# A change to a kernel

A Trainium2 kernel in Tile. Each change is traced through the code before it is run; then its result is given, and at the end why.

## The inputs

From the reference program:

~~~python
kernel_name = 'mk_prb_d2_jaxref_r8_5d6802'
~~~

The reference program's inputs, by name, type and shape:

~~~text
L0_attn_x: float32 [2, 512, 256]
L0_attn_rope_cache: float32 [512, 128]
L0_attn_position_ids: int32 [1, 512]
L0_attn_W_qkvz: float32 [256, 12288]
L0_attn_W_ba: float32 [256, 64]
L0_attn_conv_w: float32 [8192, 4]
L0_attn_dt_bias: float32 [32]
L0_attn_A_log: float32 [32]
L0_attn_norm_w: float32 [128]
L0_attn_W_out: float32 [4096, 256]
L0_ffn_w_gate_up: float32 [2048, 256]
L0_ffn_w_proj: float32 [256, 1024]
L1_attn_w_q: float32 [256, 256]
L1_attn_w_k: float32 [256, 64]
L1_attn_w_v: float32 [256, 64]
L1_attn_w_o: float32 [256, 256]
L1_attn_attn_norm_w: float32 [256]
L1_attn_moe_norm_w: float32 [256]
L1_attn_gate_w: float32 [256, 8]
L1_attn_w1: float32 [8, 256, 128]
L1_attn_w3: float32 [8, 256, 128]
L1_attn_w2: float32 [8, 128, 256]
L1_ffn_w1: float32 [1024, 256]
L1_ffn_b1: float32 [1024]
L1_ffn_w2: float32 [256, 1024]
L1_ffn_b2: float32 [256]
~~~

## The kernel

This version passes the check below. Parts that the changes do not touch are left out, as marked.

~~~python
import math
from contextlib import ExitStack, nullcontext
import numpy as np
import concourse.bass as bass
import concourse.tile as tile
from concourse import mybir
from concourse._compat import with_exitstack
F32 = mybir.dt.float32
F32R = mybir.dt.float32r
BF16 = mybir.dt.bfloat16
AF = mybir.ActivationFunctionType
ALU = mybir.AluOpType
AX = mybir.AxisListType
PSUM = bass.MemoryType.PSUM
DRAM = bass.MemoryType.DRAM
P = 128
D = 256
KD = D // P
B = 2
T = 512
N = B * T
HK = 16
HV = 32
NC = T // P
FF0 = 1024
FF1 = 1024
NH = 16
HD = 16
NE = 8
# ... lines 30 to 32 left out
def mm_group(nc, out, pairs):
    last = len(pairs) - 1
    for n, (lhsT, rhs) in enumerate(pairs):
        nc.tensor.matmul(out, lhsT, rhs, start=n == 0, stop=n == last)
def split(nc, hi, lo, src, hi_engine=None, lo_engine=None):
    if hi_engine is None or hi_engine is nc.scalar:
        nc.scalar.copy(hi, src)
    else:
        hi_engine.tensor_copy(hi, src)
    (lo_engine or nc.gpsimd).tensor_tensor(lo, src, hi.bitcast(F32), ALU.subtract)
def mm_split(nc, out, pairs, start=True, stop=True):
    steps = []
    for (ah, al), (bh, bl) in pairs:
        if bl is not None:
            steps.append((ah, bl))
        steps.append((ah, bh))
        if al is not None:
            steps.append((al, bh))
    last = len(steps) - 1
    for n, (lhsT, rhs) in enumerate(steps):
        nc.tensor.matmul(out, lhsT, rhs, start=start and n == 0, stop=stop and n == last)
def rsqrt(g, y, x):
    g.nc.gpsimd.tensor_tensor(y, x, g.half.to_broadcast(list(x.shape)), ALU.pow)
def token_layernorm(g, dst, src):
    nc = g.nc
    nt = src.shape[1]
    st = g.tmp.tile([P, nt, 6], F32, tag="bnst", name="bnst")
    mv = g.tmp.tile([P, nt, 2], F32, tag="bnmv", name="bnmv")
# ... lines 61 to 63 left out
    r = g.tmp.tile([P, nt], F32, tag="bnr", name="bnr")
# ... lines 65 to 68 left out
    return mv[:, :, 1], r
def channels(g, src, outs, tag="tr", seqs=range(B)):
    nc = g.nc
    for b in seqs:
        for k in range(KD):
            ps = g.psum(tag)
            for c in range(NC):
                nc.tensor.transpose(ps[:, c * P : (c + 1) * P], src[:, b * NC + c, k * P : (k + 1) * P], g.ident)
            outs(k, slice(b * T, (b + 1) * T), ps)
def ternary_groups(g, pool, wT, raw, width, kt):
    nc = g.nc
    for k in range(kt):
        for c0 in range(0, width, T):
            w = min(T, width - c0)
            c = slice(c0, c0 + w)
            def t(name):
                return pool.tile([P, T], BF16, tag=name, name=name)[:, :w]
# ... lines 86 to 98 left out
def ffn0(g, acc, xh, xl, w_gu, w_proj):
    nc, tc = g.nc, g.tc
    nf = FF0 // P
    with tc.tile_pool(name="f0w", bufs=1) as wp, tc.tile_pool(name="f0t", bufs=2) as tp:
        gu_raw = wp.tile([P, KD, 2 * FF0], F32, tag="gu_raw", name="gu_raw")
        pr_raw = wp.tile([P, nf, D], F32, tag="pr_raw", name="pr_raw")
        block = wp.tile([P, P], F32, tag="block", name="block")
        nc.sync.dma_start(out=block, in_=g.block)
        g.block64 = wp.tile([P, P], BF16, tag="blk", name="blk")
# ... lines 108 to 111 left out
        guT = wp.tile([P, KD, 2 * FF0], F32R, tag="guT", name="guT")
        prT = wp.tile([P, nf, D], F32R, tag="prT", name="prT")
        ternary_groups(g, tp, guT, gu_raw, 2 * FF0, KD)
        ternary_groups(g, tp, prT, pr_raw, D, nf)
        for b in range(B):
            t = slice(b * T, (b + 1) * T)
            hh = tp.tile([P, nf, T], F32R, tag="f0h", name="f0h", bufs=1)
            hl = tp.tile([P, nf, T], F32R, tag="f0l", name="f0l", bufs=1)
            tot = g.psum("lv")[0:1, :]
            for f in range(nf):
# ... lines 122 to 125 left out
                h = tp.tile([P, T], F32, tag="f0s", name="f0s")
                nc.scalar.activation(h, pg, AF.Silu)
                nc.vector.tensor_tensor(h, pu, h, ALU.mult)
                split(nc, hh[:, f, :], hl[:, f, :], h)
                sq = tp.tile([P, T], F32, tag="f0q", name="f0q")
                nc.scalar.activation(sq, h, AF.Square)
                nc.tensor.matmul(tot, g.ones[:, 0:1], sq, start=f == 0, stop=f == nf - 1)
            r = tp.tile([1, T], F32, tag="f0r", name="f0r")
# ... lines 134 to 137 left out
            rc = tp.tile([P, NC], F32, tag="f0c", name="f0c")
# ... lines 139 to 146 left out
def gates(g, pool, xh, xl, w_ba, dt_bias, a_log):
    nc, tc = g.nc, g.tc
    nt = B * NC
    def keep(name):
        return pool.tile([P, nt, HV], F32, tag=name, name=name)
    beta, ngc, neg, kd, el = keep("beta"), keep("ngc"), keep("neg"), keep("kd"), keep("el")
    rows = g.dram.tile([B, 2, HV, T], F32, tag="rows", name="rows")
    with tc.tile_pool(name="gt", bufs=1) as tp:
        def t(name):
            return tp.tile([P, nt, HV], F32, tag=name, name=name)
        wba = tp.tile([P, KD, 2 * HV], F32, tag="wba", name="wba")
        nc.sync.dma_start(out=wba, in_=w_ba.rearrange("(k p) n -> p k n", p=P))
        wh = tp.tile([P, KD, 2 * HV], F32R, tag="wbah", name="wbah")
        wl = tp.tile([P, KD, 2 * HV], F32R, tag="wbal", name="wbal")
        split(nc, wh, wl, wba, lo_engine=nc.vector)
        dtb = tp.tile([P, HV], F32, tag="dtb", name="dtb")
        nc.sync.dma_start(out=dtb, in_=dt_bias.partition_broadcast(P))
        na = tp.tile([P, HV], F32, tag="na", name="na")
# ... lines 165 to 173 left out
        upper = tp.tile([P, P], F32, tag="upper", name="upper")
        after = tp.tile([P, P], F32, tag="after", name="after")
        nc.sync.dma_start(out=upper, in_=g.upper)
        nc.sync.dma_start(out=after, in_=g.after)
        def heads(x):
            return x.rearrange("p t (g r) -> p t g r", r=2)
        nc.scalar.activation(heads(beta), bav[:, :, :, 0:2], AF.Exp, scale=-1.0)
        nc.vector.tensor_scalar(beta, beta, 1.0, None, op0=ALU.add)
        nc.vector.reciprocal(beta, beta)
        nc.vector.tensor_tensor(heads(lg), bav[:, :, :, 2:4], dtb.rearrange("p (g r) -> p g r", r=2).unsqueeze(1).to_broadcast([P, nt, HK, 2]), ALU.add)
        nc.vector.tensor_scalar(e, lg, -1.0, None, op0=ALU.mult)
        nc.vector.tensor_tensor(e, e, lg, ALU.min)
# ... lines 186 to 200 left out
        for b in range(B):
            for w, src in ((0, gc), (1, eg)):
                hc = tp.tile([P, HV, NC], F32, tag="hc", name="hc", bufs=2)
# ... lines 204 to 206 left out
                hr = tp.tile([P, P], F32, tag="hr", name="hr", bufs=2)
# ... lines 208 to 210 left out
def delta_rule(g, acc, xh, xl, w_qkvz, w_ba, conv_w, dt_bias, a_log, norm_w, w_out):
    nc, tc = g.nc, g.tc
    U = 2 * NC
    with ExitStack() as st:
        def pool(name, bufs):
            return st.enter_context(tc.tile_pool(name=name, bufs=bufs))
        wp, cp = pool("gw", 1), pool("gc", 1)
        beta, ngc, neg, kd, el, rows = gates(g, cp, xh, xl, w_ba, dt_bias, a_log)
        yp, up = pool("gy", 2), pool("gu", 1)
        conv = cp.tile([P, 64, 4], F32, tag="conv", name="conv")
        nc.sync.dma_start(out=conv, in_=conv_w)
        normw = cp.tile([P, 1], F32, tag="normw", name="normw")
# ... lines 223 to 225 left out
        for n in range(nxt):
            x = cp.tile([P, U, P], F32, tag=f"xt{n}", name=f"xt{n}")
            nc.gpsimd.memset(x, 0.0)
            xts.append(x)
        for n in range(2):
            x = cp.tile([P, U, 64], F32, tag=f"xb{n}", name=f"xb{n}")
            nc.gpsimd.memset(x, 0.0)
            xbs.append(x)
        last = []
        def table(out, in_, func, **kw):
            with ExitStack() as after:
                while last:
                    after.enter_context(tc.issue_after(last.pop()))
                last.append(nc.scalar.activation(out, in_, func, **kw).ins)
        ws = {}
        def load(name, c0, width, bufs):
            hi = wp.tile([P, KD, width], F32R, tag=f"{name}h", name=f"{name}h", bufs=bufs)
            lo = wp.tile([P, KD, width], F32R, tag=f"{name}l", name=f"{name}l", bufs=bufs)
            for c in range(0, width, 2 * P):
                raw = wp.tile([P, KD, 2 * P], F32, tag="raw", name="raw", bufs=2)
                nc.sync.dma_start(out=raw, in_=w_qkvz[:, c0 + c : c0 + c + 2 * P].rearrange("(k p) n -> p k n", p=P))
                split(nc, hi[:, :, c : c + 2 * P], lo[:, :, c : c + 2 * P], raw)
            ws[name] = hi, lo
        def convolved(name, group, b, dst):
            s = slice(b * T + group % 4 * P, b * T + (group % 4 + 1) * P)
            wh, wl = ws[name]
            ps = g.psum("mm")
            mm_split(nc, ps, [((xh[:, k, s], xl[:, k, s]), (wh[:, k, :], wl[:, k, :])) for k in range(KD)])
            tap = conv[:, group, :]
            nc.scalar.activation(dst, ps, AF.Identity, scale=tap[:, 3:4])
            for j in (1, 2, 3):
                nc.vector.scalar_tensor_tensor(dst[:, j:], ps[:, : T - j], tap[:, 3 - j : 4 - j], dst[:, j:], op0=ALU.mult, op1=ALU.add)
        class Seq:
            pass
        class Unit:
            pass
        def chunk_rows(src):
            ps = g.psum("tr").rearrange("p (c d) -> p c d", c=NC)
            for c in range(NC):
                nc.tensor.transpose(ps[:, c, :], src[:, c * P : (c + 1) * P], g.ident)
            return ps
        def squares(dst, ps):
            for c in range(NC):
                nc.scalar.activation(ps[:, c, :], ps[:, c, :], AF.Square, accum_out=dst[:, c : c + 1])
        def keys_pre(h):
            seqs = []
            for b in range(B):
                s = Seq()
                s.b, s.h = b, h
                s.k = yp.tile([P, T], F32, tag="k", name="k", bufs=8)
                convolved("wk", HK + h, b, s.k)
                seqs.append(s)
            return seqs
        def weights(h):
            if h + 1 < HK and (h + 1) % 4 == 0:
                load("wk", (HK // 4 + (h + 1) // 4) * 6 * P, T, 1)
            if h % 4 == 0:
                load("wq", h // 4 * 6 * P, T, 1)
            if h % 2 == 0:
                load("wv", (HK // 2 + h // 2) * 6 * P, T, 1)
            load("wz", h * 6 * P + T, 2 * P, 1)
        def keys_norm(h, seqs):
            for s in seqs:
                ps = chunk_rows(s.k)
                s.rows = yp.tile([P, NC, P], F32, tag="krows", name="krows", bufs=6)
                nc.scalar.copy(s.rows, ps)
                s.ss = up.tile([P, NC], F32, tag="kss", name="kss", bufs=4)
                squares(s.ss, ps)
        def keys_decay(h, seqs):
            for s in seqs:
                b = s.b
                cols = slice(b * NC, (b + 1) * NC)
                rk = up.tile([P, NC], F32, tag="rk", name="rk", bufs=2)
                r2 = up.tile([P, NC], F32, tag="r2", name="r2", bufs=2)
                s.rinv = up.tile([P, NC], F32, tag="rinv", name="rinv", bufs=4)
                nc.vector.tensor_scalar(s.ss, s.ss, 1e-6, None, op0=ALU.add)
                rsqrt(g, rk, s.ss)
                nc.vector.tensor_tensor(s.rinv, s.ss, rk, ALU.mult)
                nc.vector.tensor_tensor(r2, rk, rk, ALU.mult)
                s.c = up.tile([P, NC, 2], F32, tag="cc", name="cc", bufs=4)
                s.nc = up.tile([P, NC, 2], F32, tag="ncc", name="ncc", bufs=4)
                s.ckd = up.tile([P, NC, 2], F32, tag="ckd", name="ckd", bufs=4)
                vh = slice(2 * h, 2 * h + 2)
                nc.vector.tensor_tensor(s.c, beta[:, cols, vh], r2.unsqueeze(2).to_broadcast([P, NC, 2]), ALU.mult)
                nc.vector.tensor_scalar(s.nc, s.c, -1.0, None, op0=ALU.mult)
                nc.vector.tensor_tensor(s.ckd, s.c, kd[:, cols, vh], ALU.mult)
                s.units = []
                for r in range(2):
                    u = Unit()
                    u.s, u.r, u.vh = s, r, 2 * h + r
                    u.e = up.tile([P, NC, P], F32, tag="e", name="e", bufs=8)
                    nc.sync.dma_start(out=u.e.rearrange("p c i -> p (c i)"), in_=rows[b, 0, u.vh, :].partition_broadcast(P))
                    nc.gpsimd.affine_select(out=u.e, in_=u.e, pattern=[[0, NC], [1, P]], compare_op=ALU.is_ge, fill=-1e30, base=0, channel_multiplier=-1)
                    for c in range(NC):
                        table(u.e[:, c, :], u.e[:, c, :], AF.Exp, bias=ngc[:, b * NC + c, u.vh : u.vh + 1])
                    s.units.append(u)
                ps = g.psum("mm").rearrange("p (c i) -> p c i", c=NC)
                for c in range(NC):
                    kc = s.k[:, c * P : (c + 1) * P]
                    nc.tensor.matmul(ps[:, c, :], kc, kc, start=True, stop=True)
                s.nt = up.tile([P, U, P], F32, tag="nt", name="nt", bufs=2)
                for u in s.units:
                    for c in range(NC):
                        nc.scalar.activation(s.nt[:, u.r * NC + c, :], ps[:, c, :], AF.Identity, scale=s.nc[:, c, u.r : u.r + 1])
                    n = s.nt[:, u.r * NC : (u.r + 1) * NC, :]
                    nc.gpsimd.tensor_tensor(n, n, u.e, ALU.mult)
        def base_load(seqs):
            scr = g.dram.tile([B, U, 4, 32, 32], F32, tag="scr1", name="scr1", bufs=2)
            for s in seqs:
                for m in range(4):
                    d = slice(32 * m, 32 * m + 32)
                    nc.sync.dma_start(out=scr[s.b, :, m].rearrange("u j i -> j u i"), in_=s.nt[d, :, d])
            nb = up.tile([P, 32, 32], F32, tag="nb", name="nb", bufs=1)
            nc.sync.dma_start(out=nb.rearrange("p j i -> p (j i)"), in_=scr.rearrange("b u m j i -> (b u m) (j i)").unsqueeze(0).to_broadcast([2, 64, 1024]))
            return nb
        def base(nb, n):
            xc = up.tile([P, 16, 32], F32, tag="xc", name="xc", bufs=1)
            nc.sync.dma_start(out=xc.rearrange("p q i -> p (q i)"), in_=g.eyes)
            tmp = up.tile([P, 16, 32], F32, tag="xtmp", name="xtmp", bufs=1)
            eng = nc.gpsimd
            for j in range(31):
                nq, ni = j // 2 + 1, 31 - j
                t = tmp[:, :nq, :ni]
                eng.tensor_tensor(t, xc[:, :nq, j : j + 1].to_broadcast([P, nq, ni]), nb[:, j : j + 1, j + 1 :].to_broadcast([P, nq, ni]), ALU.mult)
                eng.tensor_tensor(xc[:, :nq, j + 1 :], xc[:, :nq, j + 1 :], t, ALU.add)
            scr = g.dram.tile([B, U, 4, 16, 2, 32], F32, tag="scr2", name="scr2", bufs=2)
            for two in range(2):
                nc.sync.dma_start(out=scr[:, :, :, :, two].rearrange("b u m q i -> (b u m) q i"), in_=xc[64 * two : 64 * two + 64])
            return scr
        def inverse(h, seqs, scr):
            for s in seqs:
                xt = xts[(2 * h + s.b) % nxt]
                x = xbs[s.b]
                for m in range(4):
                    d = slice(32 * m, 32 * m + 32)
                    nc.sync.dma_start(out=xt[d, :, d], in_=scr[s.b, :, m].rearrange("u q two i -> (q two) u i"))
                for m in range(3):
                    d = slice(32 * m, 32 * m + 32)
                    f = slice(32 * (m % 2), 32 * (m % 2) + 32)
                    nc.vector.transpose(x[d, :, f], xt[d, :, d])
                s.xt, s.x = xt, x
            for s in seqs:
                xt, x, nt = s.xt, s.x, s.nt
                s.a = up.tile([P, U, 32], F32, tag="a32", name="a32", bufs=2)
                s.ps = g.psum("lv").rearrange("p (w u i) -> p w u i", w=2, u=U)
                for d in (0, 64):
                    for u in range(U):
                        nc.tensor.matmul(s.ps[d + 32 : d + 64, 0, u, :], nt[d : d + 32, u, d + 32 : d + 64], x[d : d + 32, u, 0:32], start=True, stop=True)
                nc.scalar.copy(s.a[32:64], s.ps[32:64, 0])
                nc.vector.tensor_copy(s.a[96:128], s.ps[96:128, 0])
            for s in seqs:
                xt, x, a = s.xt, s.x, s.a
                for u in range(U):
                    nc.tensor.matmul(s.ps[32:64, 1, u, :], xt[32:64, u, 32:64], a[32:64, u, :], start=True, stop=True)
                for d in (0, 64):
                    for u in range(U):
                        nc.tensor.matmul(s.ps[d : d + 32, 1, u, :], a[d + 32 : d + 64, u, :], xt[d + 32 : d + 64, u, d + 32 : d + 64], start=True, stop=True)
                nc.vector.tensor_copy(x[32:64, :, 0:32], s.ps[32:64, 1])
                nc.scalar.copy(xt[0:32, :, 32:64], s.ps[0:32, 1])
                nc.scalar.copy(xt[64:96, :, 96:128], s.ps[64:96, 1])
            for s in seqs:
                s.a = up.tile([P, U, 64], F32, tag="a64", name="a64", bufs=2)
                s.ps = g.psum("lv").rearrange("p (u i) -> p u i", u=U)
                for u in range(U):
                    nc.tensor.matmul(s.ps[64:128, u, :], s.nt[0:64, u, 64:128], s.x[0:64, u, :], start=True, stop=True)
                nc.scalar.copy(s.a[64:128], s.ps[64:128])
            for s in seqs:
                for u in range(U):
                    nc.tensor.matmul(s.ps[0:64, u, :], s.a[64:128, u, :], s.xt[64:128, u, 64:128], start=True, stop=True)
                nc.vector.tensor_copy(s.xt[0:64, :, 64:128], s.ps[0:64])
        def queries(h, s):
            ps = g.psum("mm").rearrange("p (c i) -> p c i", c=NC)
            for c in range(NC):
                d = slice(c * P, (c + 1) * P)
                nc.tensor.matmul(ps[:, c, :], s.k[:, d], s.q[:, d], start=True, stop=True)
            for u in s.units:
                nc.vector.tensor_tensor(u.e, u.e, ps, ALU.mult)
            ps = chunk_rows(s.q)
            s.qs = up.tile([P, NC], F32, tag="qss", name="qss", bufs=4)
            squares(s.qs, ps)
        def values(u):
            ps = chunk_rows(u.v)
            u.vb = up.tile([P, NC, P], F32, tag="vb", name="vb", bufs=4)
            nc.vector.tensor_tensor(u.vb, ps, u.s.rinv.unsqueeze(2).to_broadcast([P, NC, P]), ALU.mult)
        def scan(s, c):
            t8 = s.b * NC + c
            d = slice(c * P, (c + 1) * P)
            def t2(name, bufs):
                return up.tile([P, 2, P], F32, tag=name, name=name, bufs=bufs)
            def ps4():
                return g.psum("sc").rearrange("p (w r i) -> p w r i", w=2, r=2)
            ps = ps4()
            if c:
                nc.tensor.matmul(ps[:, 0].rearrange("p r i -> p (r i)"), s.k[:, d], s.st.rearrange("p r i -> p (r i)"), start=True, stop=True)
                for u in s.units:
                    x = u.vb[:, c, :]
                    nc.vector.scalar_tensor_tensor(x, ps[:, 0, u.r], neg[:, t8, u.vh : u.vh + 1], x, op0=ALU.mult, op1=ALU.add)
            for u in s.units:
                nc.tensor.matmul(ps[:, 1, u.r], s.xt[:, u.r * NC + c, :], u.vb[:, c, :], start=True, stop=True)
            if c < NC - 1:
                v2 = t2("v2", 2)
                for u in s.units:
                    nc.scalar.activation(v2[:, u.r], ps[:, 1, u.r], AF.Identity, scale=s.ckd[:, c, u.r : u.r + 1])
            v1 = t2("v1", 2)
            for u in s.units:
                nc.scalar.activation(v1[:, u.r], ps[:, 1, u.r], AF.Identity, scale=s.c[:, c, u.r : u.r + 1])
            if c:
                qg = t2("qg", 4)
                nc.sync.dma_start(out=qg, in_=rows[s.b, 1, 2 * s.h : 2 * s.h + 2, d].unsqueeze(0).to_broadcast([P, 2, P]))
                nc.gpsimd.tensor_tensor(qg, qg, s.q[:, d].unsqueeze(1).to_broadcast([P, 2, P]), ALU.mult)
            ps = ps4()
            if c < NC - 1:
                nc.tensor.matmul(ps[:, 1].rearrange("p r i -> p (r i)"), s.rows[:, c, :], v2.rearrange("p r i -> p (r i)"), start=True, stop=True)
            for u in s.units:
                mm_group(nc, ps[:, 0, u.r], ([(s.st[:, u.r], qg[:, u.r])] if c else []) + [(v1[:, u.r], u.e[:, c, :])])
            if c < NC - 1:
                new = t2("st", 4)
                if c:
                    for u in s.units:
                        nc.vector.scalar_tensor_tensor(new[:, u.r], s.st[:, u.r], el[:, t8, u.vh : u.vh + 1], ps[:, 1, u.r], op0=ALU.mult, op1=ALU.add)
                else:
                    nc.vector.tensor_copy(new, ps[:, 1])
                s.st = new
            nc.vector.tensor_tensor(s.z[:, :, d], ps[:, 0], s.z[:, :, d], ALU.mult)
        def finish(h, seqs):
            tot = up.tile([P, B, 2, NC], F32, tag="tot", name="tot", bufs=2)
            for s in seqs:
                for u in s.units:
                    squares(tot[:, s.b, u.r, :], chunk_rows(u.z))
                e = up.tile([P, NC], F32, tag="qe", name="qe", bufs=2)
                nc.vector.tensor_scalar(e, s.qs, 1e-6 * P, 1e-12 * P, op0=ALU.mult, op1=ALU.add)
                nc.vector.scalar_tensor_tensor(tot[:, s.b], tot[:, s.b], 1.0 / P, e.unsqueeze(1).to_broadcast([P, 2, NC]), op0=ALU.mult, op1=ALU.add)
            return tot
        def project(h, seqs, tot):
            f = up.tile([P, B, 2, NC], F32, tag="ftok", name="ftok", bufs=2)
            flat = [x.rearrange("p b r c -> p (b r c)") for x in (f, tot)]
            rsqrt(g, *flat)
            return f
        def output(h, seqs, f):
            for s in seqs:
                for u in s.units:
                    for c2 in range(NC // 2):
                        po = g.psum("tr").rearrange("p (c d) -> p c d", c=2)
                        for c1 in range(2):
                            c = 2 * c2 + c1
                            nc.tensor.matmul(po[:, c1, :], u.z[:, c * P : (c + 1) * P], wo[h][:, u.r, :], start=True, stop=True)
                        for c1 in range(2):
                            c = 2 * c2 + c1
                            a = acc[:, s.b * NC + c, :]
                            nc.vector.scalar_tensor_tensor(a, po[:, c1, :], f[:, s.b, u.r, c : c + 1], a, op0=ALU.mult, op1=ALU.add)
        wo = {}
        def out_weights(h):
            w = yp.tile([P, 2, D], F32, tag="wo", name="wo", bufs=2)
            nc.sync.dma_start(out=w, in_=w_out[h])
            nc.vector.tensor_scalar(w, w, normw, None, op0=ALU.mult)
            wo[h] = w
        def keys(h, seqs):
            keys_norm(h, seqs)
            keys_decay(h, seqs)
            return base_load(seqs)
        load("wk", HK // 4 * 6 * P, T, 1)
        cur = keys_pre(0)
        weights(0)
        for s in cur:
            table(s.k, s.k, AF.Silu)
        scr = base(keys(0, cur), 0)
        inverse(0, cur, scr)
        for h in range(HK):
            more = h + 1 < HK
            if more:
                nxt_seqs = keys_pre(h + 1)
            for s in cur:
                s.q = yp.tile([P, T], F32, tag="q", name="q", bufs=4)
                convolved("wq", h, s.b, s.q)
                for u in s.units:
                    u.v = yp.tile([P, T], F32, tag="v", name="v", bufs=4)
                    convolved("wv", 2 * HK + u.vh, s.b, u.v)
            if more:
                for s in nxt_seqs:
                    table(s.k, s.k, AF.Silu)
            for s in cur:
                table(s.q, s.q, AF.Silu)
                for u in s.units:
                    table(u.v, u.v, AF.Silu)
            wh, wl = ws["wz"]
            for s in cur:
                t = slice(s.b * T, (s.b + 1) * T)
                s.z = yp.tile([P, 2, T], F32, tag="z", name="z", bufs=4)
                for u in s.units:
                    ps = g.psum("mm")
                    c = slice(u.r * P, (u.r + 1) * P)
                    mm_split(nc, ps, [((wh[:, k, c], wl[:, k, c]), (xh[:, k, t], xl[:, k, t])) for k in range(KD)])
                    u.z = s.z[:, u.r]
                    table(u.z, ps, AF.Silu)
            if more:
                weights(h + 1)
                nb = keys(h + 1, nxt_seqs)
            if h:
                f = project(h - 1, *done)
            out_weights(h)
            for s in cur:
                queries(h, s)
                for u in s.units:
                    values(u)
            if more:
                scr = base(nb, h + 1)
            for c in range(NC):
                for s in cur:
                    with tc.high_priority(1000):
                        scan(s, c)
            if h:
                output(h - 1, done[0], f)
            done = cur, finish(h, cur)
            if more:
                inverse(h + 1, nxt_seqs, scr)
                cur = nxt_seqs
        output(HK - 1, cur, project(HK - 1, *done))
def top2(g, pool, table, index, hm, gw):
    nc = g.nc
    nt = B * NC
    ps = g.psum("mm")[:, : nt * NE].rearrange("p (t e) -> p t e", e=NE)
    for i in range(nt):
        t = slice(i * P, (i + 1) * P)
        mm_split(nc, ps[:, i, :], [((hm[0][:, k, t], hm[1][:, k, t]), (gw[0][:, k, :], gw[1][:, k, :])) for k in range(KD)])
    def te(name):
        return pool.tile([P, nt, NE], F32, tag=name, name=name)
    def t1(name):
        return pool.tile([P, nt], F32, tag=name, name=name)
    def over(x):
        return x.unsqueeze(2).to_broadcast([P, nt, NE])
    p, m, s = te("gp"), t1("gm"), t1("gs")
    nc.vector.tensor_reduce(m, ps, AX.X, ALU.max)
    nc.vector.tensor_tensor(p, ps, over(m), ALU.subtract)
    table(p, p, AF.Exp)
    nc.vector.tensor_reduce(s, p, AX.X, ALU.add)
    nc.vector.reciprocal(s, s)
    nc.vector.tensor_tensor(p, p, over(s), ALU.mult)
    def best(name):
        v, at, one, first = t1(f"{name}v"), te(f"{name}a"), te(f"{name}o"), t1(f"{name}f")
        nc.vector.tensor_reduce(v, p, AX.X, ALU.max)
        nc.vector.tensor_tensor(at, p, over(v), ALU.is_equal)
        nc.vector.scalar_tensor_tensor(at, at, -100.0, index.unsqueeze(1).to_broadcast([P, nt, NE]), op0=ALU.mult, op1=ALU.add)
        nc.vector.tensor_reduce(first, at, AX.X, ALU.min)
        nc.vector.tensor_tensor(one, at, over(first), ALU.is_equal)
        return v, one
    v1, o1 = best("t")
    nc.vector.scalar_tensor_tensor(p, o1, -2.0, p, op0=ALU.mult, op1=ALU.add)
    v2, o2 = best("u")
    nc.vector.tensor_tensor(s, v1, v2, ALU.add)
    nc.vector.reciprocal(s, s)
    for v, o in ((v1, o1), (v2, o2)):
        nc.vector.tensor_tensor(v, v, s, ALU.mult)
        nc.vector.tensor_tensor(o, o, over(v), ALU.mult)
    c = pool.tile([P, NE, nt], F32, tag="gc", name="gcw")
    nc.vector.tensor_tensor(c.rearrange("p e t -> p t e"), o1, o2, ALU.add)
    pt = g.psum("mm")[: nt * NE, :P]
    nc.tensor.transpose(pt, c.rearrange("p e t -> p (e t)"), g.ident)
    cs = pool.tile([nt * NE, P], F32, tag="gcs", name="gcs")
    nc.vector.tensor_copy(cs, pt)
    rows = g.dram.tile([NE, N], F32, tag="erows", name="erows")
    nc.sync.dma_start(out=rows.rearrange("e (t p) -> (e t) p", p=P), in_=cs)
    return rows
def layer1(g, out, acc, a):
    nc, tc = g.nc, g.tc
    nt, nf = B * NC, FF1 // P
    with ExitStack() as st:
        def pool(name, bufs=1, stack=st, **kw):
            return stack.enter_context(tc.tile_pool(name=name, bufs=bufs, **kw))
        wp, cp, sp = pool("l1w"), pool("l1"), pool("l1s", 2)
        last = []
        def table(out, in_, func, **kw):
            with tc.issue_after(last.pop()) if last else nullcontext():
                last.append(nc.scalar.activation(out, in_, func, **kw).ins)
        def const(name):
            c = wp.tile([P, CONSTS[name].shape[1]], F32, tag=name, name=name)
            nc.sync.dma_start(out=c, in_=getattr(g, name))
            return c
        def column(name, src, k):
            c = wp.tile([P, k], F32, tag=name, name=name)
            nc.sync.dma_start(out=c, in_=src.rearrange("(k p) -> p k", p=P))
            return c
        def loaded(pool, name, src, shape):
            hi = pool.tile([P, *shape], F32R, tag=f"{name}h", name=f"{name}h")
            lo = pool.tile([P, *shape], F32R, tag=f"{name}l", name=f"{name}l")
            for n in range(shape[0]):
                raw = pool.tile([P, *shape[1:]], F32, tag=f"{name}r", name=f"{name}r", bufs=2)
                nc.sync.dma_start(out=raw, in_=src(n))
                split(nc, hi[:, n], lo[:, n], raw)
            return hi, lo
        def ternary_whole(dst, src, kt, width):
            n = kt * width
            raw = wp.tile([P, kt, width], F32, tag="x2", name="tw")
            nc.sync.dma_start(out=raw, in_=src.rearrange("(k p) n -> p k n", p=P))
            f = raw.rearrange("p a b -> p (a b)")
            ab = wp.tile([P, n], BF16, tag="twa", name="twa")
            s = sp.tile([P, 1], F32, tag="tws", name="tws")
# ... lines 622 to 624 left out
            hi = sp.tile([P, 1], F32, tag="twh", name="twh")
            lo = sp.tile([P, 1], F32, tag="twl", name="twl")
# ... lines 627 to 630 left out
        f1 = wp.tile([P, KD, FF1], F32R, tag="f1", name="f1")
        f2 = wp.tile([P, nf, D], F32R, tag="f2", name="f2")
        ternary_whole(f1, a["f1"], KD, FF1)
        ternary_whole(f2, a["f2"], nf, D)
        wqkv = wp.tile([P, KD, D + 8 * HD], F32, tag="wqkv", name="wqkv")
        nc.sync.dma_start(out=wqkv, in_=a["w_qkv"].rearrange("(k p) n -> p k n", p=P))
        anw = column("anw", a["anorm_w"], KD)
        wqh = wp.tile([P, KD, D + 8 * HD], F32R, tag="wqh", name="wqh")
        wql = wp.tile([P, KD, D + 8 * HD], F32R, tag="wql", name="wql")
# ... lines 640 to 645 left out
        b2s = wp.tile([P, D], F32, tag="b2s", name="b2s")
# ... lines 647 to 650 left out
        cmask = wp.tile([P, P], BF16, tag="cmask", name="cmask")
        nc.vector.tensor_copy(cmask, below)
        identb = wp.tile([P, P], BF16, tag="identb", name="identb")
        nc.vector.tensor_copy(identb, g.ident)
        xn = cp.tile([P, nt, D], F32, tag="xn1", name="xn1")
        xh = cp.tile([P, KD, N], F32R, tag="xh1", name="xh1")
        xl = cp.tile([P, KD, N], F32R, tag="xl1", name="xl1")
        at = st.enter_context(ExitStack())
        ap = pool("l1a", 1, at)
        qs = [ap.tile([P, NH // 2, T], F32R, tag=f"qs{b}", name=f"qs{b}") for b in range(B)]
        ks = [ap.tile([P, 2, 4, T], F32R, tag=f"ks{b}", name=f"ks{b}") for b in range(B)]
        v = ap.tile([P, nt, 4, 32], F32, tag="v", name="v")
# ... lines 663 to 670 left out
        for n in range(2):
            q3 = qp.tile([P, NH, 64], F32R, tag=f"q3{n}", name=f"q3{n}")
            k3 = qp.tile([P, 4, 2, 64], F32R, tag=f"k3{n}", name=f"k3{n}")
# ... lines 674 to 678 left out
        def normed(b):
# ... lines 680 to 683 left out
            r = sp.tile([P, NC], F32, tag="rms1", name="rms1")
# ... lines 685 to 688 left out
            ar = qp.tile([P, NC, 2, 8], F32, tag="ar", name="ar", bufs=2)
# ... lines 690 to 694 left out
        def qkv(b, c, r, ar):
# ... lines 696 to 703 left out
            xc = qp.tile([P, nh, 8, 2], F32, tag="xc", name="xc", bufs=2)
            xs = qp.tile([P, nh, 8, 2], F32, tag="xs", name="xs", bufs=2)
# ... lines 706 to 731 left out
        def ffn1(n):
            w = 2 * P
            t = slice(n * w, (n + 1) * w)
            hh = cp.tile([P, nf, w], F32R, tag="f1h", name="f1h")
            hl = cp.tile([P, nf, w], F32R, tag="f1l", name="f1l")
            for f in range(0, nf, 2):
                ps = g.psum("mm").rearrange("p (f t) -> p f t", f=2)
                h = sp.tile([P, 2, w], F32, tag="f1g", name="f1g")
# ... lines 740 to 742 left out
                for k2 in range(2):
                    table(h[:, k2, :], ps[:, k2, :], AF.Gelu, bias=b1s[:, f + k2 : f + k2 + 1])
                split(nc, hh[:, f : f + 2, :], hl[:, f : f + 2, :], h, hi_engine=nc.gpsimd, lo_engine=nc.vector)
            ps = g.psum("mm").rearrange("p (c d) -> p c d", c=2)
# ... lines 747 to 751 left out
        def maxima(b, kv):
            m = aq.tile([P, NC, 4], F32, tag="m", name="m")
            mp = aq.tile([P, NC, 4, 2], F32R, tag="mp", name="mp")
# ... lines 755 to 765 left out
            mt = aq.tile([8, T], F32R, tag="mt", name="mt")
# ... lines 767 to 771 left out
        def attention(b, kv, ao):
            po = g.psum("sc")
            for j in range(NC):
                w = T - j * P
                per = T // w
                e = aq.tile([P, 4, T], F32, tag="e1", name="e1")[:, :, :w]
                for h0 in range(0, 4, per):
                    ps = g.psum("tr")[:, : per * w].rearrange("p (h t) -> p h t", h=per)
                    for h4 in range(h0, h0 + per):
                        nc.tensor.matmul(ps[:, h4 - h0, :], ks[b][:, h4 % 2, kv, j * P : (j + 1) * P], qs[b][:, 2 * kv + h4 // 2, j * P :], start=h4 == h0, stop=False)
                    nc.tensor.matmul(ps[:, :, :P], identb, cmask.unsqueeze(1).to_broadcast([P, per, P]), start=False, stop=True)
                    table(e[:, h0 : h0 + per, :], ps, AF.Exp)
                for h4 in range(4):
                    nc.tensor.matmul(po[32 * h4 : 32 * h4 + 32, j * P :], v[:, b * NC + j, kv, :], e[:, h4, :], start=j == 0, stop=j == NC - 1)
            os = aq.tile([P, T], F32, tag="os", name="os")
# ... lines 787 to 790 left out
            rs = aq.tile([P, NC, 4], F32, tag="rs", name="rs")
# ... lines 792 to 795 left out
        def attended(b, ao):
            aoh = aq.tile([P, KD, T], F32R, tag="aoh", name="aoh", bufs=1)
            aol = aq.tile([P, KD, T], F32R, tag="aol", name="aol", bufs=1)
# ... lines 799 to 816 left out
        x2 = wp.tile([P, nt, D], F32, tag="x2", name="x2")
# ... lines 818 to 821 left out
        aos = [aq.tile([P, NC, D], F32, tag="ao", name="ao") for b in range(B)]
# ... lines 823 to 836 left out
        r2 = sp.tile([P, nt], F32, tag="rms", name="rms")
        for i in range(nt):
            j = sp.tile([P, D], F32, tag="junk", name="junk")
# ... lines 840 to 843 left out
        mh = mp.tile([P, KD, N], F32R, tag="mh", name="mh")
        ml = mp.tile([P, KD, N], F32R, tag="ml", name="ml")
# ... lines 846 to 848 left out
        def weighted(k, t, ps):
            nc.scalar.activation(mh[:, k, t], ps, AF.Identity, scale=mnw[:, k : k + 1])
            nc.vector.scalar_tensor_tensor(ml[:, k, t], ps, mnw[:, k : k + 1], mh[:, k, t].bitcast(F32), op0=ALU.mult, op1=ALU.subtract)
        channels(g, hm, weighted, "mm")
        rows = top2(g, mp, table, index, (mh, ml), (gwh, gwl))
        ffn1(2)
        ffn1(3)
        for b in range(B):
# ... lines 857 to 859 left out
            for e in range(NE):
                cw = mq.tile([P, T], F32, tag="cw", name="cw")
# ... lines 862 to 865 left out
                x = mq.tile([P, T], F32, tag="f1g", name="ea")
                table(x, pg, AF.Silu)
                nc.vector.tensor_tensor(x, pu, x, ALU.mult)
                nc.gpsimd.tensor_tensor(x, x, cw, ALU.mult)
                ah = mq.tile([P, T], F32R, tag="eh", name="eh")
                al = mq.tile([P, T], F32R, tag="el", name="el")
                split(nc, ah, al, x, lo_engine=nc.vector)
                for c in range(NC):
                    d = slice(c * P, (c + 1) * P)
                    mm_split(nc, pos[c // 2][:, c % 2, :], [((ah[:, d], al[:, d]), (w2h[:, e, :], w2l[:, e, :]))], start=e == 0 and c % 2 == 0, stop=e == NE - 1 and c % 2 == 1)
            for c in range(NC):
                i = b * NC + c
                o = mq.tile([P, D], F32, tag="o", name="o")
# ... lines 879 to 881 left out
def tile_two_layers(ctx: ExitStack, tc: tile.TileContext, a, out):
# ... lines 883 to 885 left out
    cp = ctx.enter_context(tc.tile_pool(name="const", bufs=1))
    xp = ctx.enter_context(tc.tile_pool(name="acts", bufs=1))
    g.tmp = ctx.enter_context(tc.tile_pool(name="tmp", bufs=2))
    g.dram = ctx.enter_context(tc.tile_pool(name="dram", bufs=1, space=DRAM))
    nt = B * NC
    acc = xp.tile([P, nt, D], F32, tag="acc", name="acc")
    nc.sync.dma_start(out=acc, in_=a["x"].rearrange("(t p) d -> p t d", p=P))
    at, first = 0, sum(c.shape[1] for n, c in CONSTS.items() if n in FIRST)
    allc = cp.tile([P, first], F32, tag="allc", name="allc")
# ... lines 895 to 899 left out
    for n, v in (("eps5", 1e-5), ("eps6", 1e-6), ("eps_f32", float(np.finfo(np.float32).eps)), ("one", 1.0), ("half", -0.5)):
        c = cp.tile([P, 1], F32, tag=n, name=n)
        nc.vector.memset(c, v)
        setattr(g, n, c)
    pp = ctx.enter_context(tc.tile_pool(name="psum", bufs=2, space=PSUM))
    g.psum = lambda tag: pp.tile([P, T], F32, tag=tag, name=tag, bufs=2)
    with tc.tile_pool(name="split", bufs=1) as hp:
        xh = hp.tile([P, KD, N], F32R, tag="xh", name="xh")
        xl = hp.tile([P, KD, N], F32R, tag="xl", name="xl")
        with tc.tile_pool(name="ln0", bufs=1) as lp:
            xn = lp.tile([P, nt, D], F32, tag="xn0", name="xn0")
# ... lines 911 to 933 left out
def _rope():
    half = HD // 2
    inv = (np.float32(1.0) / np.float32(10000.0) ** (np.arange(half, dtype=np.float32) / np.float32(half))).astype(np.float32)
    ang = np.arange(T, dtype=np.float32)[:, None] * inv[None, :]
    t = np.stack([np.cos(ang), np.sin(ang)])
    return t.reshape(2, NC, P, half).transpose(2, 0, 1, 3).reshape(P, -1)
CONSTS = _consts()
FIRST = ("ident", "ones")
def _layout(x):
    f = np.ascontiguousarray
    out = {
        "x": np.asarray(x["L0_attn_x"]).reshape(N, D),
        "consts": np.concatenate(list(CONSTS.values()), 1),
        "w_qkvz": x["L0_attn_W_qkvz"],
        "w_ba": x["L0_attn_W_ba"],
        "conv_w": np.asarray(x["L0_attn_conv_w"]).reshape(64, P, 4).transpose(1, 0, 2),
        "dt_bias": x["L0_attn_dt_bias"],
        "a_log": x["L0_attn_A_log"],
        "norm_w": x["L0_attn_norm_w"],
        "w_out": np.asarray(x["L0_attn_W_out"]).reshape(HK, 2, P, D).transpose(0, 2, 1, 3),
        "w_gu": np.asarray(x["L0_ffn_w_gate_up"]).T,
        "w_proj": np.asarray(x["L0_ffn_w_proj"]).T,
        "w_qkv": np.concatenate([np.asarray(x[f"L1_attn_w_{n}"]) for n in "qkv"], 1),
        "w_o": x["L1_attn_w_o"],
        "anorm_w": x["L1_attn_attn_norm_w"],
        "mnorm_w": x["L1_attn_moe_norm_w"],
        "gate_w": x["L1_attn_gate_w"],
        "w1": x["L1_attn_w1"],
        "w3": x["L1_attn_w3"],
        "w2": x["L1_attn_w2"],
        "f1": np.asarray(x["L1_ffn_w1"]).T,
        "b1": x["L1_ffn_b1"],
        "f2": np.asarray(x["L1_ffn_w2"]).T,
        "b2": x["L1_ffn_b2"],
    }
    return {n: f(np.asarray(v)) for n, v in out.items()}
def kernel(**inputs):
    import concourse.bacc as _bacc
    from concourse.bass_utils import run_bass_kernel_spmd as _run
    nc = _bacc.Bacc("TRN2", target_bir_lowering=False, num_devices=1, dynamic_dma_scratch_size=2048)
    arrays, args = {}, {}
    for name, v in _layout(inputs).items():
        arrays[f"in_{name}"] = v
        args[name] = nc.dram_tensor(f"in_{name}", v.shape, mybir.dt.from_np(v.dtype), kind="ExternalInput").ap()
    out = nc.dram_tensor("out_0", (N, D), F32, kind="ExternalOutput").ap()
    with tile.TileContext(nc, schedule_with_timeline_sim=True) as tc:
        tile_two_layers(tc, args, out)
    r = _run(nc, [arrays], core_ids=[0])
    y = r.results[0]["out_0"]
    return np.ascontiguousarray(y.reshape(B, T, D))
~~~

## The check

Each version is built for the chip and then run in the instruction-level simulator with its race detector on. The run must end, and the outputs must be finite and agree with the reference within bounds. A version can fail by a data race, a semaphore race, a deadlock, NaN or inf, wrong values, a read of memory that it has not written, or a refusal by the build. The simulator fills memory that was never written with NaN and refuses most reads of bytes that still belong to an earlier tile. Tile gives a tile its slot at its first write; tiles of one tag take their slots in the order in which the code first writes them, while other ready work may be reordered; a deadlock over slots is found when the kernel is built.

## Change 1, to the kernel above

~~~diff
--- before.py
+++ after.py
@@ -277,8 +277,8 @@
                 seqs.append(s)
             return seqs
         def weights(h):
-            if h + 1 < HK and (h + 1) % 4 == 0:
-                load("wk", (HK // 4 + (h + 1) // 4) * 6 * P, T, 1)
+            if h + 2 < HK and (h + 2) % 4 == 0:
+                load("wk", (HK // 4 + (h + 2) // 4) * 6 * P, T, 1)
             if h % 4 == 0:
                 load("wq", h // 4 * 6 * P, T, 1)
             if h % 2 == 0:
@@ -289,7 +289,7 @@
                 ps = chunk_rows(s.k)
                 s.rows = yp.tile([P, NC, P], F32, tag="krows", name="krows", bufs=6)
                 nc.scalar.copy(s.rows, ps)
-                s.ss = up.tile([P, NC], F32, tag="kss", name="kss", bufs=4)
+                s.ss = up.tile([P, NC], F32, tag="kss", name="kss", bufs=6)
                 squares(s.ss, ps)
         def keys_decay(h, seqs):
             for s in seqs:
@@ -297,14 +297,14 @@
                 cols = slice(b * NC, (b + 1) * NC)
                 rk = up.tile([P, NC], F32, tag="rk", name="rk", bufs=2)
                 r2 = up.tile([P, NC], F32, tag="r2", name="r2", bufs=2)
-                s.rinv = up.tile([P, NC], F32, tag="rinv", name="rinv", bufs=4)
+                s.rinv = up.tile([P, NC], F32, tag="rinv", name="rinv", bufs=6)
                 nc.vector.tensor_scalar(s.ss, s.ss, 1e-6, None, op0=ALU.add)
                 rsqrt(g, rk, s.ss)
                 nc.vector.tensor_tensor(s.rinv, s.ss, rk, ALU.mult)
                 nc.vector.tensor_tensor(r2, rk, rk, ALU.mult)
-                s.c = up.tile([P, NC, 2], F32, tag="cc", name="cc", bufs=4)
-                s.nc = up.tile([P, NC, 2], F32, tag="ncc", name="ncc", bufs=4)
-                s.ckd = up.tile([P, NC, 2], F32, tag="ckd", name="ckd", bufs=4)
+                s.c = up.tile([P, NC, 2], F32, tag="cc", name="cc", bufs=6)
+                s.nc = up.tile([P, NC, 2], F32, tag="ncc", name="ncc", bufs=6)
+                s.ckd = up.tile([P, NC, 2], F32, tag="ckd", name="ckd", bufs=6)
                 vh = slice(2 * h, 2 * h + 2)
                 nc.vector.tensor_tensor(s.c, beta[:, cols, vh], r2.unsqueeze(2).to_broadcast([P, NC, 2]), ALU.mult)
                 nc.vector.tensor_scalar(s.nc, s.c, -1.0, None, op0=ALU.mult)
@@ -313,7 +313,7 @@
                 for r in range(2):
                     u = Unit()
                     u.s, u.r, u.vh = s, r, 2 * h + r
-                    u.e = up.tile([P, NC, P], F32, tag="e", name="e", bufs=8)
+                    u.e = up.tile([P, NC, P], F32, tag="e", name="e", bufs=12)
                     nc.sync.dma_start(out=u.e.rearrange("p c i -> p (c i)"), in_=rows[b, 0, u.vh, :].partition_broadcast(P))
                     nc.gpsimd.affine_select(out=u.e, in_=u.e, pattern=[[0, NC], [1, P]], compare_op=ALU.is_ge, fill=-1e30, base=0, channel_multiplier=-1)
                     for c in range(NC):
@@ -323,7 +323,7 @@
                 for c in range(NC):
                     kc = s.k[:, c * P : (c + 1) * P]
                     nc.tensor.matmul(ps[:, c, :], kc, kc, start=True, stop=True)
-                s.nt = up.tile([P, U, P], F32, tag="nt", name="nt", bufs=2)
+                s.nt = up.tile([P, U, P], F32, tag="nt", name="nt", bufs=4)
                 for u in s.units:
                     for c in range(NC):
                         nc.scalar.activation(s.nt[:, u.r * NC + c, :], ps[:, c, :], AF.Identity, scale=s.nc[:, c, u.r : u.r + 1])
@@ -338,7 +338,7 @@
             nb = up.tile([P, 32, 32], F32, tag="nb", name="nb", bufs=1)
             nc.sync.dma_start(out=nb.rearrange("p j i -> p (j i)"), in_=scr.rearrange("b u m j i -> (b u m) (j i)").unsqueeze(0).to_broadcast([2, 64, 1024]))
             return nb
-        def base(nb, n):
+        def base(nb):
             xc = up.tile([P, 16, 32], F32, tag="xc", name="xc", bufs=1)
             nc.sync.dma_start(out=xc.rearrange("p q i -> p (q i)"), in_=g.eyes)
             tmp = up.tile([P, 16, 32], F32, tag="xtmp", name="xtmp", bufs=1)
@@ -430,7 +430,7 @@
             for u in s.units:
                 nc.scalar.activation(v1[:, u.r], ps[:, 1, u.r], AF.Identity, scale=s.c[:, c, u.r : u.r + 1])
             if c:
-                qg = t2("qg", 4)
+                qg = t2("qg", 2)
                 nc.sync.dma_start(out=qg, in_=rows[s.b, 1, 2 * s.h : 2 * s.h + 2, d].unsqueeze(0).to_broadcast([P, 2, P]))
                 nc.gpsimd.tensor_tensor(qg, qg, s.q[:, d].unsqueeze(1).to_broadcast([P, 2, P]), ALU.mult)
             ps = ps4()
@@ -483,25 +483,32 @@
             keys_norm(h, seqs)
             keys_decay(h, seqs)
             return base_load(seqs)
+        def ready(h):
+            seqs = heads[h] = keys_pre(h)
+            for s in seqs:
+                table(s.k, s.k, AF.Silu)
+        def solve(h):
+            blocks[h] = base(keys(h, heads[h]))
+        heads, blocks = {}, {}
         load("wk", HK // 4 * 6 * P, T, 1)
-        cur = keys_pre(0)
+        ready(0)
         weights(0)
-        for s in cur:
-            table(s.k, s.k, AF.Silu)
-        scr = base(keys(0, cur), 0)
-        inverse(0, cur, scr)
+        solve(0)
+        ready(1)
+        solve(1)
+        inverse(0, heads[0], blocks[0])
         for h in range(HK):
-            more = h + 1 < HK
-            if more:
-                nxt_seqs = keys_pre(h + 1)
+            cur = heads[h]
+            if h + 2 < HK:
+                seqs = heads[h + 2] = keys_pre(h + 2)
             for s in cur:
                 s.q = yp.tile([P, T], F32, tag="q", name="q", bufs=4)
                 convolved("wq", h, s.b, s.q)
                 for u in s.units:
                     u.v = yp.tile([P, T], F32, tag="v", name="v", bufs=4)
                     convolved("wv", 2 * HK + u.vh, s.b, u.v)
-            if more:
-                for s in nxt_seqs:
+            if h + 2 < HK:
+                for s in seqs:
                     table(s.k, s.k, AF.Silu)
             for s in cur:
                 table(s.q, s.q, AF.Silu)
@@ -517,9 +524,10 @@
                     mm_split(nc, ps, [((wh[:, k, c], wl[:, k, c]), (xh[:, k, t], xl[:, k, t])) for k in range(KD)])
                     u.z = s.z[:, u.r]
                     table(u.z, ps, AF.Silu)
-            if more:
+            if h + 1 < HK:
                 weights(h + 1)
-                nb = keys(h + 1, nxt_seqs)
+            if h + 2 < HK:
+                nb = keys(h + 2, seqs)
             if h:
                 f = project(h - 1, *done)
             out_weights(h)
@@ -527,8 +535,10 @@
                 queries(h, s)
                 for u in s.units:
                     values(u)
-            if more:
-                scr = base(nb, h + 1)
+            if h + 1 < HK:
+                inverse(h + 1, heads[h + 1], blocks.pop(h + 1))
+            if h + 2 < HK:
+                blocks[h + 2] = base(nb)
             for c in range(NC):
                 for s in cur:
                     with tc.high_priority(1000):
@@ -536,9 +546,7 @@
             if h:
                 output(h - 1, done[0], f)
             done = cur, finish(h, cur)
-            if more:
-                inverse(h + 1, nxt_seqs, scr)
-                cur = nxt_seqs
+            del heads[h]
         output(HK - 1, cur, project(HK - 1, *done))
 def top2(g, pool, table, index, hm, gw):
     nc = g.nc
@@ -970,7 +978,7 @@
 def kernel(**inputs):
     import concourse.bacc as _bacc
     from concourse.bass_utils import run_bass_kernel_spmd as _run
-    nc = _bacc.Bacc("TRN2", target_bir_lowering=False, num_devices=1, dynamic_dma_scratch_size=2048)
+    nc = _bacc.Bacc("TRN2", target_bir_lowering=False, num_devices=1, dynamic_dma_scratch_size=1024)
     arrays, args = {}, {}
     for name, v in _layout(inputs).items():
         arrays[f"in_{name}"] = v
~~~

### Trace

1. Hunks, in order.
 - `weights`: the "wk" load moves from lookahead 1 to lookahead 2 (tags wkh/wkl, one slot each).
 - kss, rinv, cc, ncc, ckd: 4 to 6 slots.
 - e: 8 to 12 slots of 2048 B per partition.
 - nt: 2 to 4 slots of 4096 B.
 - `base` loses its parameter `n`.
 - qg: 4 to 2 slots of 1024 B.
 - New prologue with `ready`, `solve`, and dictionaries `heads` and `blocks`; keys now run two heads ahead.
 - Loop: `keys(h + 2, ...)`, `inverse(h + 1, ...)` before the scans, `base(nb)` after it, `del heads[h]`.
 - DMA scratch: 2048 to 1024.

2. Names. `base(nb)` never used `n` in its body, and both callers now pass one argument. `heads` is a new local of `delta_rule`; the function `heads` belongs to `gates`, so nothing is shadowed. `ready` and `solve` run only after `heads, blocks = {}, {}`. At h=0, heads holds 0 and 1, and 2 is added. At h=13, `keys_pre(15)` is last. At h=14, heads[15] exists and `inverse(15, ...)` pops blocks[15], set at h=13. At h=15 both guards are false. After the loop, `cur` is still heads[15] and `done` holds it, so `del heads[h]` loses nothing.

3. Does each head see its own wk? The first load serves heads 0 to 3: `ready(0)`, `ready(1)`, then `keys_pre(2)` at h=0 and `keys_pre(3)` at h=1. Later in h=1, `weights(2)` finds (2+2)%4==0 and loads column block 4+1=5. At h=2, `keys_pre(4)` reads it. `weights(6)` runs at h=5, after `keys_pre(7)`; `weights(10)` at h=9, after `keys_pre(11)`. `weights(14)` is stopped by `h + 2 < HK`. The single slot waits only for readers earlier in the code. wq, wv and wz keep their old places, before the head that reads them.

4. Are the slots enough, counting owners at each allocation?
 - e: four per head. At h=0, heads 0, 1, 2 own 12. At h=1, head 3 takes the slots of head 0, last read in `scan` at h=0, earlier in the code.
 - k (8 slots) and krows (6): three heads need 6 each.
 - rinv, c, nc and ckd: 6, read no later than `values` or `scan` of their head.
 - nt: at h, `keys(h + 2)` is written while nt of h+1 still awaits `inverse(h + 1)`. That makes 4. Head h was inverted at h-1, or in the prologue for head 0.
 - nb, xc, xtmp: one each. `base_load(h + 2)` follows `base` of h+1 from the previous trip; in the prologue each `solve` is complete before the next.
 - scr2: in the prologue heads 0 and 1 each write their own scratch; at h, `inverse(h + 1)` reads its scratch before `base(nb)` writes a new one.
 - scr1: read straight away into nb.
 No allocation waits for a reader written after it.

5. Does qg with 2 slots stall? `scan` runs (s0,c1), (s1,c1), (s0,c2)... The third qg takes the slot of (s0,c1), whose last reader is the `mm_group` of that scan. The wait points backward, so it costs overlap only.

6. Can `inverse(h + 1)` overwrite an xt that `scan(h)` still needs? It now precedes the scans in the code. Its buffer is `xts[(2 * h + s.b) % nxt]`, with the assignment of `nxt` among lines 223 to 225, which are left out. With 4, h=0 owns 0 and 1, h=1 owns 2 and 3, and h=2 returns to 0 and 1 at trip 1, after the scans of h=0. With 2 or 3, values of head h would be replaced before its scans. The printed evidence: `xbs` uses a literal `range(2)` with `xbs[s.b]`, while xts is indexed by head as well as sequence, which would be pointless with 2. The lines do not state the number, so this stays a residual risk.

7. Other state of `inverse`. xbs is shared by all heads, but x is read only inside `inverse`, and Tile orders the next rewrite after those reads. xt blocks left zero by the memset stay unwritten: only diagonal and upper blocks are written. The two allocations of "lv" per sequence are as before, in the same order, and nothing else in the loop takes "lv". PSUM is four tags (tr, mm, lv, sc) times 2 banks, 8 in all.

8. The `table` chain. Its order per trip is Silu of k(h+2), q, v and z, then Exp of head h+2. In the prologue it is Silu k0, Exp 0, Silu k1, Exp 1. Each edge points to an earlier activation; the Exps wait for the e DMA and `affine_select`, which need only slots free per step 4. No cycle appears. The scans carry high priority but make no `table` call.

9. Does `u.e` stay right? `keys_decay` multiplies n by u.e, and `queries` changes u.e one or two trips later, in its own head's tile. The prologue's heads 0 and 1 reach `queries` at h=0 and h=1. DRAM `rows` is complete from `gates`.

10. Space, bytes per partition, with nxt taken as 4.
 - gu: e 24576, nt 16384, nb 4096, xc and xtmp 4096, a32 2048, a64 4096, vb 8192, v1, v2, qg 6144, st 4096, small tiles 1536: 75264.
 - gy: k 16384, krows 12288, q 8192, v 8192, z 16384, wo 4096: 65536.
 - gw: wk, wq, wv 24576, wz 4096, raw 4096: 32768.
 - gc: five gate tiles 5120, conv 1024, normw 32, xt 16384, xb 4096: 26656.
 - split 16384; acts 8192; tmp, from its printed tiles, 576; const about 1184 if `ones` is 128 wide.
 The sum is about 226560. The Trainium skill on SBUF gives 224 KiB active, 229376 B, less the DMA scratch. If that carveout is the parameter, 228352 remain, leaving about 1.8 KiB. Under the old 2048 only about 0.8 KiB would remain, which fits the scratch having been cut to make room. `_consts` and part of `tile_two_layers` are left out, so the margin is not exact.

11. Does the smaller scratch harm a DMA? Every printed DMA is issued on `nc.sync`, and the skill's DMA page says only GpSimd-issued DMAs use descriptor rings in SBUF. No printed DMA relies on the scratch.

12. Forecast. Slots, weight lifetimes, dictionary life and table order all close on printed lines. The riskiest new access is `inverse(h + 1)` writing xt ahead of `scan(h)`; `xts[(2 * h + s.b) % nxt]` separates them provided nxt is 4, which the indexing suggests. Second is the narrow SBUF margin. A pass is expected; if nxt were smaller, wrong values would be the likely failure.

Verdict before the run: it passes the check (chance of passing: 79 in 100).

### Result

The version passed the check.

## Why change 1 passed

A near version deadlocked:

~~~text
DeadlockException: Deadlock detected!
Tile wkh_2589 (needed by I-2593, InstTensorCopy from kernel.py::39) is waiting for a slot of tag 'wkh' (without tag= or offset=, a tile's tag is its name) of pool 'gw' (bufs=1); all of that tag's slots are held by wkh_1056.
Tile qg_2334 (needed by I-2335, InstDMACopy from kernel.py::434) is waiting for a slot of tag 'qg' (without tag= or offset=, a tile's tag is its name) of pool 'gu' (bufs=2); all of that tag's slots are held by qg_2284, qg_2309.
[cut]
~~~

From that version to this one:

~~~diff
--- before.py
+++ after.py
@@ -290,5 +290,5 @@
                 s.rows = yp.tile([P, NC, P], F32, tag="krows", name="krows", bufs=6)
                 nc.scalar.copy(s.rows, ps)
-                s.ss = up.tile([P, NC], F32, tag="kss", name="kss", bufs=4)
+                s.ss = up.tile([P, NC], F32, tag="kss", name="kss", bufs=6)
                 squares(s.ss, ps)
         def keys_decay(h, seqs):
@@ -298,12 +298,12 @@
                 rk = up.tile([P, NC], F32, tag="rk", name="rk", bufs=2)
                 r2 = up.tile([P, NC], F32, tag="r2", name="r2", bufs=2)
-                s.rinv = up.tile([P, NC], F32, tag="rinv", name="rinv", bufs=4)
+                s.rinv = up.tile([P, NC], F32, tag="rinv", name="rinv", bufs=6)
                 nc.vector.tensor_scalar(s.ss, s.ss, 1e-6, None, op0=ALU.add)
                 rsqrt(g, rk, s.ss)
                 nc.vector.tensor_tensor(s.rinv, s.ss, rk, ALU.mult)
                 nc.vector.tensor_tensor(r2, rk, rk, ALU.mult)
-                s.c = up.tile([P, NC, 2], F32, tag="cc", name="cc", bufs=4)
-                s.nc = up.tile([P, NC, 2], F32, tag="ncc", name="ncc", bufs=4)
-                s.ckd = up.tile([P, NC, 2], F32, tag="ckd", name="ckd", bufs=4)
+                s.c = up.tile([P, NC, 2], F32, tag="cc", name="cc", bufs=6)
+                s.nc = up.tile([P, NC, 2], F32, tag="ncc", name="ncc", bufs=6)
+                s.ckd = up.tile([P, NC, 2], F32, tag="ckd", name="ckd", bufs=6)
                 vh = slice(2 * h, 2 * h + 2)
                 nc.vector.tensor_tensor(s.c, beta[:, cols, vh], r2.unsqueeze(2).to_broadcast([P, NC, 2]), ALU.mult)
~~~

The change is most easily broken in slot lifetimes: `nb = keys(h + 2, seqs)` is written before `queries`, `values` and `scan` of head h. Three heads then own per-sequence tiles at once. `values` reads `s.rinv` and `scan` reads `s.c` and `s.ckd`, so each of these tags needs 3 × 2 = 6 slots if head h+2's tiles are not to wait for readers written later, and `bufs=6` gives them. In the passing kernel `keys(h + 1, ...)` kept two heads alive, so 4 were enough.

With `bufs=4`, heads 0 and 1 fill every slot, and the tiles of head 2 wait for readers written later. A likely cycle: head 2's `s.c` waits for the scans of head 0. Their `mm_group` reads `u.e` after `queries`. The "mm" tile of `queries` comes after both "mm" tiles of `keys_decay` for head 2, which hold the two banks until activations scaled by `s.nc`, computed from `s.c`, have read them.

The cut message names only `wkh` and `qg`. Both fit as tiles behind that stall: `qg_2334` waits for scans that cannot end, and the `wkh` reload waits for the old weights' last convolutions. The deciding rule comes from the code's lifetimes and Tile's order of first writes within a tag; the message confirms a slot deadlock.

On a chip. No chip run of this version is shown, and a pass in the simulator leaves that open.

The trace in hindsight. The forecast was right. Step 4 decided it: it counted three live heads and found "rinv, c, nc and ckd: 6, read no later than `values` or `scan` of their head". That is the count the near version breaks. The sums of step 10 recount to 226560 B. Step 6 rested on the left-out value of `nxt`, and step 10 on left-out constants and a guess about the scratch. The pass settles that the build fits and that the outputs agree; it does not print `nxt`.

To carry over. When a producer is moved one more iteration ahead of its consumers, recount the live owners of every tag whose last reader is in the later consumer, small per-sequence scalars as well as large tiles, and compare the count with `bufs`.
